# A change to a kernel

A Trainium2 kernel in raw Bass. Each change is traced through the code before it is run; then its result is given, and at the end why.

## The kernel

This version passes the check below. Parts that the changes do not touch are left out, as marked.

~~~python
import concourse.bass as bass
from concourse import mybir
ALU = mybir.AluOpType
ACT = mybir.ActivationFunctionType
AX = mybir.AxisListType
# ... lines 6 to 11 stand in the diff
CTX = 77
KC = D // P
CH = S // QUAD
# ... lines 15 to 17 left out
NT = (CTX + LANES - 1) // 2
# ... lines 19 to 21 left out
BACK = 64
PICK = 7
KR = BACK + NT
RUN = CH * (CTX + 1)
SEG = CH * (NT + LANES)
TILES = B * S // P
TOK = B * S
E = 16
G = 4
I = 128
MS = 2
# ... lines 33 to 39 stand in the diff
PW = 3 * B * XW // PICK
DUMP = 2 * TOK
# ... lines 42 to 45 left out
GT = 8
LAG = 2
# ... lines 48 to 50 left out
def build(nc, x, ctx, gate_w, gate_b, we1, be1, we2, be2, we3, be3, ws1, bs1, ws2, bs2, ws3, bs3, out):
# ... lines 52 to 54 left out
        return nc.alloc_psum_tensor(name, shape, dt)
    def sem(name):
# ... lines 57 to 67 stand in the diff
    def place(name, shape, dt=F32, at=None):
        cursor = top if at is None else at
        off = cursor[0]
        cursor[0] = off + size(shape, dt)
        assert cursor[0] <= nc.sbuf_usable_end, (name, cursor[0])
        return nc.alloc_sbuf_tensor_at(name, shape, dt, offset=off)
    ident = place("ident", [P, P])
# ... lines 75 to 77 left out
    sm = place("sm", [P, 10, CH])
# ... lines 79 to 87 left out
    xk = place("xk", [P, TILES, XW])
    w13_at = top[0]
    w13 = place("w13", [P, KC, E, WD])
    w2_at = top[0]
    w2 = place("w2", [P, E, WD])
    cost = place("cost", [P, CTX, CH], at=[w2_at])
    sw1 = place("sw1", [P, KC, MS * I])
    sw3 = place("sw3", [P, KC, MS * I])
    sw2 = place("sw2", [P, MS, D])
    sb1 = place("sb1", [P, MS])
# ... lines 98 to 104 stand in the diff
    ids = place("ids", [P, TILES])
    slot = place("slot", [P, 2, TILES], I32)
    wt = place("wt", [P, 2, TILES])
    etab = place("etab", [P, SLOT_TILES], I32)
    first_row = place("first_row", [P, E])
    lanes = place("lanes", [P, 8])
    landed = place("landed", [P, 8], I32)
    fill_row = place("fill_row", [P, E], I32)
    idx = place("idx", [P, 8], I32)
# ... lines 114 to 117 left out
    ctx_mean = place("ctx_mean", [CTX, B])
    low = top[0]
# ... lines 120 to 126 stand in the diff
    split_row = (split_at - r_at) // (4 * W)
    M = place("M", [P, NT, W])
    cst = place("cst", [P, NT, W])
    f_at = top[0]
    F = place("F", [P, NT, W])
    v_at = top[0]
    V = place("V", [P, NT + 1, W], BF16)
    A = place("A", [P, NT + 1, W], BF16)
    raw_at = top[0]
    raw = place("raw", [P, 2, NT, CH])
    xT = place("xT", [P, 2, KC, 4, P])
# ... lines 138 to 146 stand in the diff
    pick = place("pick", [CTX, KR], BF16, at=[pick_at])
    assert pick_at + size([CTX, KR], BF16) <= raw_at
    inv = place("inv", [P, CTX, CH], at=[f_at])
    rest = place("rest", [P, CTX, CH], at=[m_at])
    cursor = [low]
# ... lines 152 to 175 left out
    mask = place("mask", [P, 2, NT, CH], BF16, at=[r_at])
    maskU = place("maskU", [P, KR, CH], BF16, at=[raw_at])
    maskT = place("maskT", [KR, TILES, P], BF16, at=[m_at])
    cursor = [low]
# ... lines 180 to 183 left out
    gs, gk, gp = (place(n, [P, GT, G], at=cursor) for n in ("gs", "gk", "gp"))
# ... lines 185 to 222 stand in the diff
    back = [place(f"back{g}", [P, 4, 2, D], at=cursor) for g in range(2)]
    assert cursor[0] <= prev_at
    back += [place("back2", [P, 4, 2, D], at=[low]), place("back3", [P, 4, 2, D], at=[r_at])]
    assert low + size([P, 4, 2, D], F32) <= r_at
    cursor = [w13_at]
    back += [place(f"back{g}", [P, 4, 2, D], at=cursor) for g in range(4, 8)]
    psT = [[ps(f"psT{h}{c}", [P, 4, P]) for c in range(KC)] for h in range(2)]
    psD = [ps(f"psD{h}", [P, 4, P]) for h in range(2)]
    psC = [ps(f"psC{i}", [P, 512]) for i in range(2)]
    psA = [psC[c][:, 0:B * CTX] for c in range(KC)]
    psM = psD[1][:, :, :].rearrange("p a b -> p (a b)")[:, 0:B * CTX]
    psS = psC[0][:, 384:384 + CTX]
    psG = psC[0][:, 464:464 + E]
    psW = psD[0][:, 0, 0:KC * E].rearrange("p (c e) -> p c e", c=KC)
    psQ = psC[1][0:CTX, 0:B * E].rearrange("i (b e) -> i b e", b=B)
    psL = psD[0][:, :, :].rearrange("p a b -> p (a b)").rearrange("p (t e) -> p t e", e=E)
# ... lines 239 to 245 stand in the diff
    def ys(u):
        return (ys_near, ys_far)[u % 8 // 4][:, u % 4, :]
    spare = psD[0][:, :, :].rearrange("p a b -> p (a b)")
# ... lines 249 to 258 left out
    def live(i, c):
        return not isinstance(i, int) or 0 <= 8 * i + c < SLOT_TILES
    def head(i, c):
        return isinstance(i, int) and 8 * i + c < 0
# ... lines 263 to 329 left out
    biases_loaded = sem("biases_loaded")
    expert_weights_loaded = sem("expert_weights_loaded")
    filled = sem("filled")
    fill_ready = sem("fill_ready")
# ... lines 334 to 347 left out
    ids_staged = sem("ids_staged")
# ... lines 349 to 364 left out
    x_gated = sem("x_gated")
# ... lines 366 to 378 stand in the diff
    silu_done = sem("silu_done")
# ... lines 380 to 385 left out
    etab_ready = sem("etab_ready")
    shared_small = sem("shared_small")
    tail_in = [sem(f"tail_in{i}") for i in range(8)]
# ... lines 389 to 394 stand in the diff
    passed = sem("passed")
# ... lines 396 to 400 left out
    def ends_out(b, lo, hi):
        at = PAD + b * (QUAD * RUN - PAD) + CH * lo
        dst = bass.AP(tensor=cost_skew.tensor, offset=at, ap=[[RUN, QUAD], [HALF + 2 * PAD * b, 2], [1, (hi - lo) * CH]])
# ... lines 404 to 427 left out
        return bass.AP(tensor=t, offset=lo * CH, ap=[[CTX * CH, P], [(CTX - hi - lo) * CH, 2], [1, (hi - lo) * CH]])
    with nc.Block() as block:
        @block.sync
        def _(sp):
            sp.dma_start(ctx_sb[:, :, :], ctx.rearrange("b i d -> i b d")).then_inc(ctx_loaded, 16)
            for g in range(4):
                sp.dma_start(xk[:, 8 * g:8 * g + 8, 0:D], x_rows[:, 8 * g:8 * g + 8, :]).then_inc(x_loaded[g], 16)
# ... lines 435 to 468 left out
            sp.dma_start(gb[:, :], gate_b.partition_broadcast(P)).then_inc(shared_small, 16)
# ... lines 470 to 476 stand in the diff
                sp.dma_start(mask_skew[:, :, lo:hi, :].rearrange("p s t k -> p s (t k)"),
                             mask[:, :, lo:hi, :].rearrange("p s t k -> p s (t k)")).then_inc(mask_out, 16)
                for rows in MASK_READS:
                    if rows[0] == lo:
                        sp.wait_ge(mask_out, 16 * (part + 1))
                        for h in range(2 if lo else 1):
                            for b in range(B):
                                sp.dma_start(*mask_rows(b, h, *rows)).then_inc(mask_in, 16)
            sp_row = [sp.alloc_register(f"sp_row{u}") for u in range(8)]
            sp.wait_ge(fill_rows_ready, 1)
# ... lines 487 to 502 stand in the diff
            sp.wait_ge(spare_filled, 16 * SPARE_TILES)
            sp.wait_ge(filled, 16 * E)
            sp.wait_ge(scattered[0], 32 * (GT - LAG) * (TILES // GT))
            sp.wait_ge(scattered[1], 32 * LAG * (TILES // GT))
            for u in range(8):
                load_slots(0, u)
            with sp.Fori(1, SLOT_TILES // 8) as i:
# ... lines 510 to 520 left out
            sp.wait_ge(h_ready, 2 * EARLY)
            for g in range(4):
                load_results(g)
            sp.wait_ge(y_done, SLOT_TILES)
            for g in range(4, 8):
                load_results(g)
            for g in range(7):
                sp.wait_ge(combined, g + 1)
                sp.dma_start(out_rows[:, 4 * g:4 * g + 4, :], xk[:, 4 * g:4 * g + 4, 0:D]).then_inc(out_done, 16)
            for j in range(2):
                sp.wait_ge(z_used, 2 * 7 + j + 1)
                sp.dma_start(out_rows[:, 28 + 2 * j:30 + 2 * j, :], xk[:, 28 + 2 * j:30 + 2 * j, 0:D]).then_inc(out_done, 16)
            for u in range(8):
                sp.wait_ge(res_out[u], 16 * len(range(u, SLOT_TILES, 8)))
            sp.wait_ge(out_done, 16 * 9)
        @block.gpsimd
        def _(pool):
            pool.memset(zeros[:, :], 0.0).then_inc(zeros_ready, 1)
            pool.memset(ident[:, :], 0.0).then_inc(pool_step, 1)
            pool.memset(ones[:, :], 1.0)
            pool.memset(eps[:, :], EPS)
            pool.memset(tiny[:, :], 1e-30).then_inc(fill_ready, 1)
            pool.memset(mean_w[:, :], 1.0 / D).then_inc(const_ready, 1)
            pool.wait_ge(pool_step, 1)
            pool.affine_select(out=ident[:, :], in_=ident[:, :], compare_op=ALU.not_equal, fill=1.0, base=0,
                               pattern=[[-1, P]], channel_multiplier=1).then_inc(const_ready, 1)
# ... lines 547 to 551 left out
            pool.affine_select(out=before[:, :], in_=before[:, :], compare_op=ALU.is_gt, fill=0.0, base=0,
                               pattern=[[1, P]], channel_multiplier=-1).then_inc(const_ready, 1)
            pool.affine_select(out=low_e[:, :, :], in_=low_e[:, :, :], compare_op=ALU.is_gt, fill=0.0, base=0,
                               pattern=[[1, G], [-1, G]], channel_multiplier=0).then_inc(const_ready, 1)
# ... lines 556 to 559 left out
            pool.iota(first_row[:, :], [[RG, E]], base=0, channel_multiplier=0,
                      allow_small_or_imprecise_dtypes=True).then_inc(const_ready, 1)
            for n, (lo, each) in enumerate(((0, TOK // (P // 2)), (P // 2, P // (P // 2)))):
                pool.wait_ge(const_ready, 7 + n)
                pool.iota(base_e[lo:lo + P // 2, :], [[each, E]], base=0, channel_multiplier=0,
                          allow_small_or_imprecise_dtypes=True).then_inc(const_ready, 1)
            pool.wait_ge(const_ready, 9)
            pool.iota(ids[:, :], [[2, TILES]], base=0, channel_multiplier=2 * TILES,
# ... lines 568 to 575 stand in the diff
            pool.tensor_copy(ctx_rest[:, :, :], ctx_sb[:, :, :])
            pool.tensor_copy(ctx_split[:, 0, :, 0:D], ctx_sb[:, :, :]).then_inc(split_step, 1)
# ... lines 578 to 588 left out
            for lo, hi, base, step in ((0, BACK, 0, -1), (BACK, KR, 1 - CTX, 1)):
                pool.affine_select(out=pick[:, lo:hi], in_=pick[:, lo:hi], compare_op=ALU.not_equal, fill=1.0, base=base,
                                   pattern=[[step, hi - lo]], channel_multiplier=1).then_inc(pick_ready, 1)
# ... lines 592 to 607 left out
            pool.iota(tile_no[:, :], [[1, SLOT_TILES]], base=0, channel_multiplier=0,
                      allow_small_or_imprecise_dtypes=True).then_inc(tables_ready, 1)
# ... lines 610 to 615 stand in the diff
            h_by = {9: 1, 28: 4, 42: 6, 47: 7, 48: 8, 54: 9, 56: 10, 62: 11}
            z_by = {19: 1, 34: 3, 35: 4, 50: 5, 51: 6, 58: 7, 60: 8}
# ... lines 618 to 624 stand in the diff
                        pool.wait_ge(gathered, gathered_by[k])
                    if k in turned_by:
# ... lines 627 to 629 left out
                    if k in h_by:
                        pool.wait_ge(h_ready, h_by[k])
# ... lines 632 to 640 stand in the diff
                                             ALU.mult)
            ins.then_inc(diag_ready, 1)
            def send(i, u):
                pool.wait_ge(y_read, 8 * i + u + 1)
                if not isinstance(i, int) or 8 * i + u + 4 <= SLOT_TILES:
                    pool.wait_ge(h_done, 8 * i + u + 4)
# ... lines 647 to 657 left out
        def _(act):
# ... lines 659 to 661 left out
            for c in range(KC):
                act.activation(ctxT[:, c, :, :].rearrange("p b i -> p (b i)"), psA[c], ACT.Copy,
                               scale=2.0).then_inc(ctxT_ready, 1)
# ... lines 665 to 674 left out
            def inverse_std(h):
                s = slice(CH // 2 * h, CH // 2 * (h + 1))
                act.wait_ge(var_ready, h + 1)
                act.activation(sm[:, 3, s], sm[:, 2, s], ACT.Ln).then_inc(log_ready, 1)
                act.wait_ge(log_ready, h + 1)
                act.activation(sm[:, 1, s], sm[:, 3, s], ACT.Exp, scale=-0.5).then_inc(std_ready, 1)
            def scaled(n):
                act.wait_ge(dist_ready, n + 1)
                act.wait_ge(norm_ready, n // 4 + 1)
                for k in range(4 * n, 4 * n + 4):
                    ins = act.activation(cost[:, :, k], psD[n % 2][:, k % 4, 0:CTX], ACT.Identity,
                                         scale=sm[:, 1, k:k + 1], bias=sm[:, 9, k:k + 1])
# ... lines 687 to 689 left out
            act.activation(gwT[:, :, :], psW, ACT.Copy).then_inc(gate_ready, 1)
            copy_turned(1)
            act.wait_ge(aa_spread, 1)
            act.activation(aa_row[:, :], psS, ACT.Copy).then_inc(row_ready, 1)
# ... lines 694 to 701 left out
            for part in range(len(PARTS)):
# ... lines 703 to 707 left out
                act.activation(r, c, ACT.Ln, bias=tiny[:, :]).then_inc(logged, 1)
                act.wait_ge(logged, part + 1)
                act.activation(r, r, ACT.Exp, scale=-0.5).then_inc(inverted, 1)
            def skewed(part):
                lo, hi = PARTS[part]
                act.wait_ge(cost_in[part], 32)
                act.activation(cst[:, lo:hi, 1:W].rearrange("p t (s k) -> p t s k", s=2),
                               raw[:, :, lo:hi, :].rearrange("p s t k -> p t s k"), ACT.Copy).then_inc(cst_ready, 1)
# ... lines 716 to 722 left out
            def mean_rows(lo, hi):
                for T in range(lo, hi):
                    if T >= 2:
                        act.wait_ge(x_mean_step, T - 1)
                    act.activation(psC[0][:, T % 2 * D:T % 2 * D + D], xk[:, T, 0:D], ACT.Copy, scale=-1.0 / D,
                                   accum_out=xk[:, T, XM:XW]).then_inc(x_mean_step, 1)
# ... lines 729 to 736 left out
            act.activation(ctx_sb[:, :, 0:E], psQ, ACT.Copy, scale=-0.5).then_inc(ctx_gate_read, 1)
# ... lines 738 to 742 left out
            for n in range(PICK):
                act.wait_ge(ctx_picked, n + 1)
                act.activation(ctx_parts[:, :, :, :].rearrange("r s b d -> r (s b d)")[:, PW * n:PW * n + PW],
                               psC[n % 2][0:KR, 0:PW], ACT.Copy).then_inc(picks_copied, 1)
# ... lines 747 to 751 left out
            act.activation(xk[:, :, D:XM], psL, ACT.Copy).then_inc(x_gate_ready, 1)
# ... lines 753 to 755 left out
            act.activation(minus[:, :], ident[:, :], ACT.Copy, scale=-1.0).then_inc(minus_ready, 1)
            act.activation(bs2_rows[0:1, :], bs2b[0:1, :], ACT.Copy)
            act.activation(bs2_part[:, 0, :], bs2b[:, :], ACT.Copy).then_inc(bs2_step, 1)
            act.wait_ge(bs2_left, 1)
            act.activation(bs2_rows[QUAD:QUAD + 1, :], psB[QUAD:QUAD + 1, :], ACT.Copy)
            act.activation(bs2_part[:, 1, :], psB, ACT.Copy).then_inc(bs2_step, 1)
            act.wait_ge(bs2_left, 2)
            act.activation(bs2_rows[2 * QUAD:2 * QUAD + 1, :], psB[2 * QUAD:2 * QUAD + 1, :],
                           ACT.Copy).then_inc(bs2_split, 1)
# ... lines 765 to 767 left out
            def mask_turns(g):
                act.wait_ge(mask_turned, g + 1)
                act.activation(maskT[:, GT * g + 4:GT * g + 8, :].rearrange("i t p -> i (t p)"),
# ... lines 771 to 777 stand in the diff
                act.activation(x2T[:, n // 2, :, lo:lo + 2 * P],
# ... lines 779 to 786 stand in the diff
            def shared_silu_half(g, m):
                act.wait_ge(h_ready, 2 * g + m + 1)
                if g >= 2:
                    act.wait_ge(z_ready, 2 * (g if g == 6 else g - 1))
                act.activation(silu[:, silu_half(g), m, :], psT[m][0][:, :, :].rearrange("p a b -> p (a b)"), ACT.Silu,
                               bias=sb1[:, m:m + 1]).then_inc(silu_ready, 1)
            def squares(*Ts):
                for T in Ts:
# ... lines 795 to 799 left out
                    act.activation(square[:, T % 2, :], xk[:, T, 0:D], ACT.Square, bias=xk[:, T, XM:XW],
                                   accum_out=sm[:, 2, T:T + 1]).then_inc(squared2, 1)
# ... lines 802 to 805 left out
            for g in range(TILES // GT):
# ... lines 807 to 809 left out
                act.activation(sm[:, 3, s], sm[:, 2, s], ACT.Ln, scale=1.0 / D, bias=eps[:, :]).then_inc(log2_ready, 1)
                act.wait_ge(log2_ready, g + 1)
                act.activation(sm[:, 1, s], sm[:, 3, s], ACT.Exp, scale=-0.5).then_inc(std2_ready, 1)
                squares(n, n + 1)
                exponentials(g)
                for pair in range(GT // 2):
# ... lines 816 to 824 stand in the diff
                else:
# ... lines 826 to 836 left out
            def act_step_of(i, c):
                q = 8 * i + c
                if live(i, c + 2):
# ... lines 840 to 842 left out
                    if not head(i, c - 2):
# ... lines 844 to 852 stand in the diff
                    if not head(i, c - 2):
                        act.wait_ge(gated, q - 1)
                    act.activation(sg[:, c % 2, :], psH[c % 4][:, 0:P], ACT.Silu,
                                   bias=w13f[:, bass.ds(e + D, 1)]).then_inc(silu_done, 1)
            act.wait_ge(etab_ready, 1)
            act.wait_ge(expert_weights_loaded, 112)
            pipeline(act, act_step_of)
            def scale_rows(g, *ws):
                act.wait_ge(tail_in[g], 16)
                for w in ws:
                    for T in range(4 * g, 4 * g + 4):
                        ins = act.activation(back[g][:, T % 4, w, :], back[g][:, T % 4, w, :], ACT.Copy,
                                             scale=wt[:, w, T:T + 1])
# ... lines 866 to 871 left out
            for u in range(4, 8):
                act.wait_ge(res_out[u], 16 * len(range(u, SLOT_TILES, 8)))
# ... lines 874 to 879 left out
        def _(pe):
            pe.wait_ge(const_ready, 2)
            pe.wait_ge(ctx_loaded, 16)
            for c in range(KC):
                for b in range(B):
                    mm = pe.transpose(psC[c][:, b * CTX:(b + 1) * CTX], ctx_sb[:, b, c * P:(c + 1) * P],
                                      ident[0:CTX, 0:CTX])
            mm.then_inc(ctx_turned, 1)
            pe.wait_ge(weights_loaded, 16)
            for c in range(KC):
                mm = pe.transpose(psW[:, c, :], gw[:, c * P:(c + 1) * P], ident[0:E, 0:E])
            mm.then_inc(gate_turned, 1)
            def centre():
                pe.wait_ge(ctxT_ready, KC)
                for c in range(KC):
                    mm = pe.matmul(psM, mean_w[:, :], ctxT[:, c, :, :].rearrange("p b i -> p (b i)"),
                                   start=(c == 0), stop=(c == KC - 1))
                mm.then_inc(mean_spread, 1)
                pe.wait_ge(squares_ready, KC)
                for b in range(B):
                    for c in range(KC):
                        mm = pe.matmul(psS[QUAD * b:QUAD * b + QUAD, :], ones[:, :], ctx_sq[:, c, b, :],
                                       start=(c == 0), stop=(c == KC - 1))
                mm.then_inc(aa_spread, 1)
# ... lines 904 to 907 left out
            def turn(n):
# ... lines 909 to 912 left out
                for c in range(KC):
                    for k in range(4):
                        mm = pe.transpose(psT[h][c][:, k, :], xk[:, 4 * n + k, c * P:(c + 1) * P], ident[:, :])
                mm.then_inc(turned, 1)
            def distances(n):
# ... lines 918 to 924 left out
                for k in range(4):
                    for b in range(B):
                        for c in range(KC):
                            mm = pe.matmul(psD[h][QUAD * b:QUAD * b + QUAD, k, 0:CTX],
                                           xT[:, h, c, k, QUAD * b:QUAD * b + QUAD], ctxT[:, c, b, :],
                                           start=(c == 0), stop=(c == KC - 1))
                mm.then_inc(dist_ready, 1)
# ... lines 932 to 939 left out
            for c in range(KC):
                mm = pe.matmul(psG, mean_w[:, :], gwT[:, c, :], start=(c == 0), stop=(c == KC - 1))
            mm.then_inc(gate_mean, 1)
            pe.wait_ge(gate_centred, 1)
            for b in range(B):
                for c in range(KC):
                    mm = pe.matmul(psQ[:, b, :], ctxT[:, c, b, :], gwT[:, c, :], start=(c == 0), stop=(c == KC - 1))
            mm.then_inc(ctx_gated, 1)
            def turn_nat(n):
                if n >= 2:
                    pe.wait_ge(nat_copied, n - 1)
                for c in range(KC):
                    for k in range(4):
                        mm = pe.transpose(psT[n % 2][c][:, k, :], xk[:, 4 * n + k, c * P:(c + 1) * P], ident[:, :])
                mm.then_inc(nat_turned, 1)
            def gate(n):
                pe.wait_ge(nat_copied, n + 1)
                for k in range(4):
                    for c in range(KC):
                        mm = pe.matmul(psL[:, 4 * n + k, :], xT[:, n % 2, c, k, :], gwT[:, c, :],
                                       start=(c == 0), stop=(c == KC - 1))
                mm.then_inc(x_gated, 1)
# ... lines 962 to 995 left out
            def turn_mask(T):
                dst = turned_bank(T // GT, T % GT // 4)[:, T % 4 * P:(T % 4 + 1) * P]
                pe.transpose(dst[0:BACK, :], maskU[:, 0:BACK, T], identb[:, :])
                mm = pe.transpose(dst[BACK:KR, :], maskU[:, BACK:KR, CH - 1 - T], identb[:, :])
                if T % GT == GT - 1:
                    mm.then_inc(mask_turned, 1)
            for T in range(2 * GT):
                turn_mask(T)
            def gather(T):
# ... lines 1005 to 1014 left out
                for part in range(3):
                    for b in range(B):
                        mm = pe.matmul(bank[QUAD * b:QUAD * b + QUAD, :], maskT[:, T, QUAD * b:QUAD * b + QUAD],
# ... lines 1018 to 1029 stand in the diff
                out_ = psR[:, GT * g:GT * g + GT, :]
                pe.matmul(out_, before[:, :], ohb[:, GT * g:GT * g + GT, :], start=True, stop=False)
                pe.matmul(out_, onesb[:, :], base_e[:, :].unsqueeze(1).to_broadcast([P, GT, E]), start=False, stop=False)
                if g:
                    pe.matmul(out_, onesb[:, :], prevb[:, g, :].unsqueeze(1).to_broadcast([P, GT, E]),
                              start=False, stop=False)
                for t in range(GT - 1):
                    later = GT - 1 - t
                    mm = pe.matmul(psR[:, GT * g + t + 1:GT * g + GT, :], onesb[:, :],
                                   ohb[:, GT * g + t, :].unsqueeze(1).to_broadcast([P, later, E]),
                                   start=False, stop=(t == GT - 2))
                mm.then_inc(ranked, 1)
            def shared_h_part(g, m, w):
# ... lines 1043 to 1051 left out
                for c in range(KC):
                    mm = pe.matmul(psT[m][w][:, :, :].rearrange("p a b -> p (a b)"),
                                   (sw1, sw3)[w][:, c, m * P:(m + 1) * P], x2T[:, g, c, :],
                                   start=(c == 0), stop=(c == KC - 1))
                if w:
                    mm.then_inc(h_ready, 1)
# ... lines 1058 to 1060 left out
            def shared_z_tile(g, j, u):
# ... lines 1062 to 1071 left out
                for m in range(MS):
                    mm = pe.matmul(z, silu[:, silu_half(g), m, (2 * j + u) * P:(2 * j + u + 1) * P], sw2[:, m, :],
                                   start=False, stop=(g < 7 and m == MS - 1))
                if g == 7:
# ... lines 1076 to 1078 left out
                    for w in range(2):
                        mm = pe.matmul(z, diag[:, w, 2 * j + u, :], back[7][:, 2 * j + u, w, :],
                                       start=False, stop=(w == 1))
                if u:
                    mm.then_inc(z_ready, 1)
# ... lines 1084 to 1131 left out
            pe.matmul(psN, onesb[:, :], prevb[:, TILES // GT, :], start=True, stop=True).then_inc(counted, 1)
            pe.wait_ge(x2T_ready, TILES // 2)
            warm_up(4, psD[0])
            for g in range(TILES // GT - 1, EARLY + AHEAD):
                shared_h(g, 0)
                shared_h(g, 1)
                shared_z(g - 1)
# ... lines 1139 to 1154 stand in the diff
                        pe.wait_ge(gated, q - 3)
# ... lines 1156 to 1162 stand in the diff
                if live(i, c - 2):
                    e = expert(pe, pe_expert, c - 2)
                    pe.wait_ge(gated, q - 1)
                    if not head(i, c - 4):
                        pe.wait_ge(y_read, q - 3)
                    pe.matmul(psY[c % 2], hgT[:, (c - 2) % 4, :], w2f[:, bass.ds(e, D)],
                              start=True, stop=True).then_inc(y_done, 1)
            pe.wait_ge(etab_ready, 1)
# ... lines 1171 to 1175 left out
            pe.wait_ge(y_read, SLOT_TILES)
# ... lines 1177 to 1182 left out
        def _(dve):
# ... lines 1184 to 1193 left out
            def variance(s, ready):
# ... lines 1195 to 1200 left out
                dve.tensor_scalar(sm[:, 2, s], sm[:, 6, s], 1.0 / D, EPS, ALU.mult, ALU.add).then_inc(ready, 1)
# ... lines 1202 to 1214 left out
            def norms(h):
# ... lines 1216 to 1220 left out
                dve.tensor_tensor(sm[:, 9, s], sm[:, 6, s], t, ALU.mult).then_inc(norm_ready, 1)
# ... lines 1222 to 1229 left out
            dve.tensor_copy(identb[:, :], ident[:, :]).then_inc(parts_ready, 1)
# ... lines 1231 to 1419 left out
            def shared_add(g):
                for j in range(2):
                    n = 2 * g + j
                    dve.wait_ge(z_ready, n + 1)
                    pair = xk[:, 2 * n:2 * n + 2, 0:D]
# ... lines 1425 to 1488 left out
            def place_rows(g):
# ... lines 1490 to 1492 left out
                link(dve.tensor_tensor(prod_s[:, :, :, :], psR[:, s, :].unsqueeze(1).to_broadcast(two), oh[:, :, s, :],
                                       ALU.mult))
# ... lines 1495 to 1501 stand in the diff
            dve.wait_ge(x_gate_ready, 1)
# ... lines 1503 to 1506 left out
            for g in range(TILES // GT):
# ... lines 1508 to 1516 left out
                dve.tensor_tensor(sm[:, 4, s], xk[:, s, XM], sm[:, 1, s], ALU.mult).then_inc(norm2_ready, 1)
# ... lines 1518 to 1548 left out
            dve.tensor_scalar(jump[:, :], te[:, :], -float(P), float(RG), ALU.mult, ALU.add)
            link(dve.tensor_tensor_scan(tend[:, :], one_e[:, :], te[:, :], 0.0, ALU.mult, ALU.add))
# ... lines 1551 to 1556 stand in the diff
            shared_act_half(TILES // GT - 1, 0)
            link(dve.tensor_reduce(tmp[:, 0:SLOT_TILES], passed_e[:, :, :], AX.X, ALU.add))
            shared_act_half(TILES // GT - 1, 1)
            dve.tensor_scalar(etab[:, :], tmp[:, 0:SLOT_TILES], float(E - 1), float(WD), ALU.min, ALU.mult)
# ... lines 1561 to 1567 stand in the diff
            for g in range(TILES // GT, EARLY + AHEAD):
                shared_act_half(g, 0)
# ... lines 1570 to 1572 left out
            def dve_step_of(i, c):
                q = 8 * i + c
                if live(i, c - 3):
# ... lines 1576 to 1580 left out
                    dve.tensor_tensor(ys(r), psY[r % 2], b2f[:, bass.ds(e, D)],
                                      ALU.add).then_inc(y_read, 1)
                if live(i, c + 2):
# ... lines 1584 to 1586 left out
                    if not head(i, c - 2):
                        dve.wait_ge(h_done, q - 1)
# ... lines 1589 to 1599 stand in the diff
                        dve.wait_ge(y_done, q - 3)
# ... lines 1601 to 1607 stand in the diff
            parts_of = (0, 2, 4, 6, 8, 9, 10)
            def combine(g, w):
                rows = xk[:, 4 * g:4 * g + 4, 0:D]
                if g in whole or (g and w):
                    dve.wait_ge(scaled_rows, parts_of[g] - 1 + w)
                    ins = dve.tensor_tensor(rows, back[g][:, :, w, :], rows, ALU.add)
# ... lines 1614 to 1623 left out
            def shared_add_half(g, j):
                n = 2 * g + j
                dve.wait_ge(z_ready, n + 1)
                pair = xk[:, 2 * n:2 * n + 2, 0:D]
# ... lines 1628 to 1670 left out
~~~

## The check

Each version is built for the chip and then run in the instruction-level simulator with its race detector on. The run must end, and the outputs must be finite and agree with the reference within bounds. A version can fail by a data race, a semaphore race, a deadlock, NaN or inf, wrong values, a read of memory that it has not written, or a refusal by the build. The simulator fills memory that was never written with NaN and refuses most reads of bytes that still belong to an earlier tile.

## Change 1, to the kernel above

~~~diff
--- before.py
+++ after.py
@@ -6,6 +6,7 @@
 F32 = mybir.dt.float32
 BF16 = mybir.dt.bfloat16
 I32 = mybir.dt.int32
+U16 = mybir.dt.uint16
 P = 128
 QUAD = 32
 B, S, D = 4, 1024, 256
@@ -33,7 +34,8 @@
 SLOT_TILES = (2 * TOK + E * (P - 1)) // P
 SPARE_TILES = 16
 RG = TOK + P
-ROW = D + 2
+HALF_ROW = D + 16
+ROW = HALF_ROW
 WD = D + 2
 XW = D + E + 1
 XM = D + E
@@ -57,11 +59,12 @@
         return nc.alloc_semaphore(name)
     cost_skew = nc.dram_tensor("cost_skew", (2 * P * RUN + 4 * LANES * CH,), F32, kind="Internal").ap()
     mask_skew = nc.dram_tensor("mask_skew", (P, 2, NT + LANES, CH), BF16, kind="Internal").ap()
-    slot_rows = nc.dram_tensor("slot_rows", (E * RG + SPARE_TILES * P, ROW), F32, kind="Internal").ap()
+    slot_rows = nc.dram_tensor("slot_rows", (2 * (E * RG + SPARE_TILES * P), HALF_ROW), U16, kind="Internal").ap()
     results = nc.dram_tensor("results", (DUMP, D), F32, kind="Internal").ap()
+    slot_pairs = slot_rows.rearrange("(s h) q -> s (h q)", h=2)
     top = [(nc.sbuf_base + 63) // 64 * 64]
     def size(shape, dt):
-        n = 2 if dt is BF16 else 4
+        n = 2 if dt in (BF16, U16) else 4
         for k in shape[1:]:
             n *= k
         return (n + 31) // 32 * 32
@@ -98,7 +101,7 @@
     sb3 = place("sb3", [P, MS])
     gwT = place("gwT", [P, KC, E])
     gb = place("gb", [P, E])
-    fill = place("fill", [P, ROW])
+    fill = place("fill", [P, 2 * HALF_ROW], U16)
     before = place("before", [P, P], BF16)
     onesb = place("onesb", [P, P], BF16)
     base_e = place("base_e", [P, E], BF16)
@@ -120,7 +123,7 @@
     ends = place("ends", [P, 2, NT, CH])
     r_at = top[0]
     R = place("R", [P, NT + 1, W])
-    top[0] = r_at + 13504
+    top[0] = r_at + 12224
     m_at = top[0]
     split_at = m_at - size([CTX, 3, B, XW], BF16)
     ctx_split = place("ctx_split", [CTX, 3, B, XW], BF16, at=[split_at])
@@ -138,9 +141,9 @@
     ctx_sb = place("ctx_sb", [CTX, B, D])
     ctx_rest = place("ctx_rest", [CTX, B, D])
     ctxT = place("ctxT", [P, KC, B, CTX])
-    top[0] = max(top[0], m_at + 82336)
+    aa_row = place("aa_row", [P, CTX])
+    top[0] = max(top[0], m_at + 83968)
     front_end = top[0]
-    aa_row = place("aa_row", [P, CTX])
     ctx_parts = place("ctx_parts", [KR, 3, B, XW], BF16)
     root = place("root", [P, CTX, CH], at=[v_at])
     pick_at = v_at + size([P, CTX, CH], F32)
@@ -185,38 +188,41 @@
     r1, r2 = (place(n, [P, GT], at=cursor) for n in ("r1", "r2"))
     slotf = place("slotf", [P, 2, GT], at=cursor)
     te, tend, one_e, jump = (place(n, [P, E], at=cursor) for n in ("te", "tend", "one_e", "jump"))
+    tile_no = place("tile_no", [P, SLOT_TILES], at=cursor)
+    tile_row = place("tile_row", [P, SLOT_TILES], at=cursor)
+    rowtab = place("rowtab", [P, SLOT_TILES], I32, at=cursor)
+    rowf = place("rowf", [P, SLOT_TILES], at=cursor)
+    prevb = place("prevb", [P, TILES // GT + 1, E], BF16, at=cursor)
     assert cursor[0] <= r_at
     jumps = place("jumps", [P, SLOT_TILES, E], at=[low])
     cursor = [r_at]
     prod_s, prod_w = (place(n, [P, 2, GT, E], at=cursor) for n in ("prod_s", "prod_w"))
+    norm_at = cursor[0]
     passed_e = place("passed_e", [P, SLOT_TILES, E], at=cursor)
+    norm = place("norm", [P, 4, D], at=[norm_at])
     tmp = place("tmp", [P, 512], at=cursor)
     square = tmp[:, :].rearrange("p (two d) -> p two d", two=2)
-    tile_no = place("tile_no", [P, SLOT_TILES], at=cursor)
-    tile_row = place("tile_row", [P, SLOT_TILES], at=cursor)
     sg = place("sg", [P, 2, P], at=cursor)
     hgT = place("hgT", [P, 4, P], at=cursor)
-    rowtab = place("rowtab", [P, SLOT_TILES], I32, at=cursor)
-    rowf = place("rowf", [P, SLOT_TILES], at=cursor)
     assert cursor[0] <= m_at
     w_now = place("w_now", [P, 4, KC, 2 * I], at=[m_at])
     assert size([P, 4, KC, 2 * I], F32) <= size([KR, TILES, P], BF16)
     cursor = [m_at + size([KR, TILES, P], BF16)]
     stage_at = cursor[0]
-    stage = place("stage", [P, TILES, ROW], at=cursor)
+    stage = place("stage", [P, TILES, 2, HALF_ROW], U16, at=cursor)
+    stage_ids = stage[:, :, 0, D:D + 4].bitcast(F32)
     prev_at = cursor[0]
-    prevb = place("prevb", [P, TILES // GT + 1, E], BF16, at=cursor)
     x2T_at = cursor[0]
     x2T = place("x2T", [P, TOK // 512, KC, 512], at=cursor)
-    diag = place("diag", [P, 2, 4, P], at=[x2T_at + 4 * size([P, KC, 512], F32)])
+    diag = place("diag", [P, 2, 4, P], at=[x2T_at + 5 * size([P, KC, 512], F32)])
     silu_at = cursor[0]
     silu = place("silu", [P, 2, MS, 512], at=cursor)
     assert cursor[0] <= front_end, (cursor[0], front_end)
     ys_far = place("ys_far", [P, 4, D], at=[silu_at])
     b2 = place("b2", [P, E, WD], at=[prev_at])
     cursor = [stage_at]
-    xs = place("xs", [P, 8, ROW], at=cursor)
-    xsT = place("xsT", [P, 4, KC, P], at=cursor)
+    xsT = place("xsT", [P, 8, KC, P], at=cursor)
+    slot_ids = place("slot_ids", [P, 8, 2], at=cursor)
     ys_near = place("ys_near", [P, 4, D], at=cursor)
     assert cursor[0] <= prev_at
     cursor = [cursor[0]]
@@ -239,7 +245,6 @@
     psR = psD[1][:, :, :].rearrange("p a b -> p (a b)").rearrange("p (t e) -> p t e", e=E)
     psN = psC[0][:, 0:E]
     psB = psC[1][:, 0:D]
-    psX = [psD[h][:, 0:2, :].rearrange("p a b -> p (a b)") for h in range(2)]
     psH = [psT[0][h][:, 0:2, :].rearrange("p a b -> p (a b)") for h in range(2)] + [psC[h][:, 0:2 * P] for h in range(2)]
     psY = [psT[1][h][:, 0:2, :].rearrange("p a b -> p (a b)") for h in range(2)]
     psZ = [[psT[1][j][:, :, :].rearrange("p a b -> p (a b)") for j in range(2)], [psC[j][:, :] for j in range(2)]]
@@ -366,13 +371,13 @@
     x_gate_ready = sem("x_gate_ready")
     spare_filled = sem("spare_filled")
     staged = sem("staged")
+    normed = sem("normed")
+    row_pads = sem("row_pads")
     h_ready = sem("h_ready")
     silu_ready = sem("silu_ready")
     act_ready = sem("act_ready")
     z_ready = sem("z_ready")
     z_used = sem("z_used")
-    x_turned = sem("x_turned")
-    xT_copied = sem("xT_copied")
     h_done = sem("h_done")
     w_act = sem("w_act")
     w_dve = sem("w_dve")
@@ -389,6 +394,7 @@
     scattered = [sem(f"scattered{late}") for late in range(2)]
     split_step = sem("split_step")
     xs_loaded = [sem(f"xs_loaded{i}") for i in range(8)]
+    ids_loaded = [sem(f"ids_loaded{i}") for i in range(8)]
     res_out = [sem(f"res_out{i}") for i in range(8)]
     zeros_ready = sem("zeros_ready")
     bs2_loaded = sem("bs2_loaded")
@@ -470,7 +476,7 @@
             sp.dma_start(bs2b[:, :], bs2.partition_broadcast(P)).then_inc(bs2_loaded, 16)
             sp.wait_ge(fill_ready, 3)
             for n in range(SPARE_TILES):
-                sp.dma_start(slot_rows[E * RG + n * P:E * RG + (n + 1) * P, :], fill[:, :]).then_inc(spare_filled, 16)
+                sp.dma_start(slot_pairs[E * RG + n * P:E * RG + (n + 1) * P, :], fill[:, :]).then_inc(spare_filled, 16)
             for part, lo in enumerate(MASK_CUTS):
                 hi = NT if part == 0 else MASK_CUTS[part - 1]
                 sp.wait_ge(mask_ready, part + 1)
@@ -487,16 +493,21 @@
             for e in range(E):
                 sp.reg_load(sp_row[e % 4], fill_row[0:1, e:e + 1])
                 at = sp.snap(sp_row[e % 4], min_val=e * RG, max_val=e * RG + TOK)
-                sp.dma_start(slot_rows[bass.ds(at, P), :], fill[:, :]).then_inc(filled, 16)
+                sp.dma_start(slot_pairs[bass.ds(at, P), :], fill[:, :]).then_inc(filled, 16)
             sp.wait_ge(h_ready, 2 * 4)
-            sp.dma_start(b2[:, :, 0:D], be2.partition_broadcast(P)).then_inc(biases_loaded, 16)
+            sp.dma_start(b2[:, 0:E - 1, 0:D], be2[0:E - 1, :].partition_broadcast(P)).then_inc(biases_loaded, 16)
+            sp.wait_ge(h_ready, 2 * 5)
+            sp.dma_start(b2[:, E - 1:E, 0:D], be2[E - 1:E, :].partition_broadcast(P)).then_inc(biases_loaded, 16)
             def load_slots(i, u):
                 if u % 4 == 0:
                     load_four(sp, sp_row, rowtab, i, u)
-                at = sp.snap(sp_row[u % 8], min_val=0, max_val=E * RG + (SPARE_TILES - 1) * P)
-                sp.dma_start(xs[:, u, :], slot_rows[bass.ds(at, P), :]).then_inc(xs_loaded[u], 16)
+                at = sp.snap(sp_row[u % 8], min_val=0, max_val=2 * (E * RG + (SPARE_TILES - 1) * P))
+                rows = slot_rows[bass.ds(at, 2 * P), :]
+                sp.dma_start_transpose(xsT[:, u, :, :].bitcast(U16), rows[:, 0:D]).then_inc(xs_loaded[u], 16)
+                sp.dma_start(slot_ids[:, u, :].bitcast(U16), rows.rearrange("(s h) q -> s h q", h=2)[:, 0, D:D + 4]
+                             ).then_inc(ids_loaded[u], 16)
             def load_later(i, u):
-                sp.wait_ge(x_turned, 8 * i + u - 7)
+                sp.wait_ge(h_done, 8 * i + u - 7)
                 sp.wait_ge(id_copied, 8 * i + u - 7)
                 load_slots(i, u)
             sp.wait_ge(etab_ready, 1)
@@ -568,8 +579,9 @@
                       allow_small_or_imprecise_dtypes=True).then_inc(const_ready, 1)
             pool.iota(ramp[:, :], [[1, QUAD]], base=0, channel_multiplier=0,
                       allow_small_or_imprecise_dtypes=True).then_inc(ramp_ready, 1)
-            pool.memset(fill[:, 0:D], 0.0).then_inc(fill_ready, 1)
-            pool.iota(fill[:, D:ROW], [[1, 2]], base=DUMP, channel_multiplier=1,
+            pool.memset(fill[:, :].bitcast(F32), 0.0).then_inc(fill_ready, 1)
+            pool.wait_ge(fill_ready, 2)
+            pool.iota(fill[:, D:D + 4].bitcast(F32), [[1, 2]], base=DUMP, channel_multiplier=1,
                       allow_small_or_imprecise_dtypes=True).then_inc(fill_ready, 1)
             pool.memset(pick[:, :], 0.0).then_inc(pick_ready, 1)
             pool.wait_ge(ctx_loaded, 16)
@@ -610,6 +622,9 @@
             pool.wait_ge(tables_ready, 1)
             pool.iota(tile_row[:, :], [[P, SLOT_TILES]], base=0, channel_multiplier=1,
                       allow_small_or_imprecise_dtypes=True).then_inc(tables_ready, 1)
+            pool.memset(stage[:, :, 0, D + 4:HALF_ROW], 0).then_inc(row_pads, 1)
+            pool.memset(stage[:, :, 1, D:HALF_ROW], 0).then_inc(row_pads, 1)
+            pool.wait_ge(row_pads, 2)
             gathered_by = {1: 15, 2: 17, 3: 18, 5: 20, 14: 23, 16: 25, 17: 26, 21: 28, 30: 30, 31: 31, 32: 32}
             turned_by = {6: 5, 8: 6, 10: 7, 12: 8, 22: 9, 23: 10, 25: 11, 27: 12, 36: 13, 38: 14, 39: 15, 41: 16}
             ranked_by = {13: 2, 29: 3, 43: 4}
@@ -618,7 +633,7 @@
             for T in range(TILES):
                 if T % GT == 0:
                     pool.wait_ge(routed, T // GT + 1)
-                    pool.wait_ge(staged, T + GT)
+                    pool.wait_ge(staged, (T + GT) // 2)
                 for w in range(2):
                     k = 2 * T + w
                     if k in gathered_by:
@@ -632,9 +647,10 @@
                     if k in z_by:
                         pool.wait_ge(z_ready, z_by[k])
                     pool.indirect_dma_start(
-                        out=slot_rows, out_offset=bass.IndirectOffsetOnAxis(ap=slot[:, w, T:T + 1], axis=0),
-                        in_=stage[:, T, :], in_offset=None).then_inc(scattered[T % GT // (GT - LAG)], 16)
+                        out=slot_pairs, out_offset=bass.IndirectOffsetOnAxis(ap=slot[:, w, T:T + 1], axis=0),
+                        in_=stage[:, T, :, :].rearrange("p h q -> p (h q)"), in_offset=None).then_inc(scattered[T % GT // (GT - LAG)], 16)
             pool.wait_ge(etab_ready, 1)
+            pool.wait_ge(h_ready, 2 * 6)
             for w in range(2):
                 for u in range(4):
                     ins = pool.tensor_scalar(diag[:, w, u, :], ident[:, :], wt[:, w, TILES - 4 + u:TILES - 3 + u], None,
@@ -771,7 +787,7 @@
                                turned_bank(g, 1), ACT.Copy).then_inc(maskT_act, 1)
             mask_turns(0)
             act.wait_ge(const_ready, CONSTS)
-            act.activation(stage[:, :, D:D + 1], ids[:, :].unsqueeze(2), ACT.Copy).then_inc(ids_staged, 1)
+            act.activation(stage_ids[:, :, 0:1], ids[:, :].unsqueeze(2), ACT.Copy).then_inc(ids_staged, 1)
             def turned2(n):
                 act.wait_ge(x2_turned, n + 1)
                 lo = n % 2 * 2 * P
@@ -779,8 +795,16 @@
                                psD[0][:, :, :].rearrange("p (c u) t -> p c (u t)", c=KC),
                                ACT.Copy).then_inc(x2T_ready, 1)
             def stage_tile(T):
-                act.activation(stage[:, T, 0:D], xk[:, T, 0:D], ACT.Identity, scale=sm[:, 1, T:T + 1],
-                               bias=sm[:, 4, T:T + 1]).then_inc(staged, 1)
+                if T % 2 == 0 and T >= 4:
+                    act.wait_ge(staged, T // 2 - 1)
+                act.activation(norm[:, T % 4, :], xk[:, T, 0:D], ACT.Identity, scale=sm[:, 1, T:T + 1],
+                               bias=sm[:, 4, T:T + 1]).then_inc(normed, 1)
+            def stage_halves(n):
+                act.wait_ge(normed, 2 * n + 2)
+                at = n % 2 * 2
+                act.activation(stage[:, 2 * n:2 * n + 2, :, 0:D],
+                               norm[:, at:at + 2, :].bitcast(U16).rearrange("p t (d h) -> p t h d", h=2),
+                               ACT.Copy).then_inc(staged, 1)
             def exponentials(g):
                 act.wait_ge(shifted, g + 1)
                 act.activation(orig[:, GT * g:GT * g + GT, :], t1[:, :, :], ACT.Exp).then_inc(expd, 1)
@@ -816,9 +840,11 @@
                     stage_tile(GT * g + 2 * pair)
                     if pair:
                         turned2(GT // 2 * g + pair - 1)
+                        stage_halves(GT // 2 * g + pair - 1)
                     stage_tile(GT * g + 2 * pair + 1)
                     if pair == 1:
                         squares(n + 2)
+                stage_halves(GT // 2 * g + GT // 2 - 1)
                 turned2(GT // 2 * g + GT // 2 - 1)
                 if g == 0:
                     mask_turns(2)
@@ -844,9 +870,6 @@
                         act.wait_ge(h_done, q - 1)
                     act.activation(w_now[:, (c + 2) % 4, 1, :], w13f[:, bass.ds(E * WD + e, 2 * I)],
                                    ACT.Copy).then_inc(w_act, 1)
-                    act.wait_ge(x_turned, q + 3)
-                    act.activation(xsT[:, (c + 2) % 4, :, :].rearrange("p c t -> p (c t)"),
-                                   psX[c % 2], ACT.Copy).then_inc(xT_copied, 1)
                 if live(i, c):
                     e = expert(act, act_expert, c)
                     act.wait_ge(h_done, q + 1)
@@ -1018,12 +1041,12 @@
                                        ctx_parts[:, part, b, :], start=(part == 0), stop=(part == 2))
                 mm.then_inc(gathered, 1)
             def turn2(n):
-                pe.wait_ge(staged, 2 * n + 2)
+                pe.wait_ge(normed, 2 * n + 2)
                 if n:
                     pe.wait_ge(x2T_ready, n)
                 for u in range(2):
                     for c in range(KC):
-                        mm = pe.transpose(psD[0][:, 2 * c + u, :], stage[:, 2 * n + u, c * P:(c + 1) * P], ident[:, :])
+                        mm = pe.transpose(psD[0][:, 2 * c + u, :], norm[:, (2 * n + u) % 4, c * P:(c + 1) * P], ident[:, :])
                 mm.then_inc(x2_turned, 1)
             def ranks(g):
                 pe.wait_ge(oh_ready, g + 1)
@@ -1139,16 +1162,8 @@
             pe_expert = [pe.alloc_register(f"pe_expert{u}") for u in range(8)]
             def pe_step_of(i, c):
                 q = 8 * i + c
-                if live(i, c + 2):
-                    r = c + 2
-                    pe.wait_ge(xs_loaded[r % 8], 16 * (i + r // 8 + 1))
-                    if not head(i, c):
-                        pe.wait_ge(xT_copied, q + 1)
-                    for k in range(KC):
-                        mm = pe.transpose(psX[r % 2][:, k * P:(k + 1) * P], xs[:, r % 8, k * P:(k + 1) * P], ident[:, :])
-                    mm.then_inc(x_turned, 1)
                 if live(i, c):
-                    pe.wait_ge(xT_copied, q + 1)
+                    pe.wait_ge(xs_loaded[c % 8], 16 * (i + c // 8 + 1))
                     pe.wait_ge(w_act, q + 1)
                     pe.wait_ge(w_dve, q + 1)
                     if not head(i, c - 4):
@@ -1156,7 +1171,7 @@
                     for lo in (0, I):
                         for k in range(KC):
                             mm = pe.matmul(psH[c % 4][:, lo:lo + P], w_now[:, c % 4, k, lo:lo + I],
-                                           xsT[:, c % 4, k, :], start=(k == 0), stop=(k == KC - 1))
+                                           xsT[:, c % 8, k, :], start=(k == 0), stop=(k == KC - 1))
                     mm.then_inc(h_done, 1)
                 if live(i, c + 1) and (c + 1) % 4 == 0:
                     load_four(pe, pe_expert, etab, i, c + 1)
@@ -1495,7 +1510,7 @@
                 link(dve.tensor_reduce(slotf[:, :, :], prod_s[:, :, :, :], AX.X, ALU.add))
                 if g == 0:
                     dve.wait_ge(ids_staged, 1)
-                dve.tensor_copy(stage[:, s, D + 1:ROW], slotf[:, 0, :].unsqueeze(2))
+                dve.tensor_copy(stage_ids[:, s, 1:2], slotf[:, 0, :].unsqueeze(2))
                 dve.tensor_copy(slot[:, :, s], slotf[:, :, :]).then_inc(routed, 1)
             dve.wait_ge(shared_small, 96)
             dve.wait_ge(const_ready, CONSTS)
@@ -1551,6 +1566,7 @@
             link(weigh(TILES // GT - 1))
             sq = [P, SLOT_TILES, E]
             dve.wait_ge(tables_ready, 2)
+            dve.wait_ge(staged, TILES // 2)
             link(dve.tensor_tensor(passed_e[:, :, :], tend[:, :].unsqueeze(1).to_broadcast(sq),
                                    tile_no[:, :].unsqueeze(2).to_broadcast(sq), ALU.is_le))
             start(dve.tensor_tensor(jumps[:, :, :], passed_e[:, :, :], jump[:, :].unsqueeze(1).to_broadcast(sq), ALU.mult))
@@ -1561,7 +1577,7 @@
             shared_add(TILES // GT - 2)
             link(dve.tensor_reduce(rowf[:, :], jumps[:, :, :], AX.X, ALU.add))
             link(dve.tensor_tensor(rowf[:, :], rowf[:, :], tile_row[:, :], ALU.add))
-            dve.tensor_copy(rowtab[:, :], rowf[:, :]).then_inc(etab_ready, 1)
+            dve.tensor_scalar(rowtab[:, :], rowf[:, :], 2.0, None, ALU.mult).then_inc(etab_ready, 1)
             link(dve.tensor_scalar(te[:, 0:8], lanes[:, :], tend[:, E - 1:E], -3.5, ALU.add, ALU.add))
             link(dve.tensor_scalar(te[:, 0:8], te[:, 0:8], 0.125, ROUND, ALU.mult, ALU.add))
             dve.tensor_scalar(landed[:, :], te[:, 0:8], -ROUND, 16.0, ALU.add, ALU.mult).then_inc(landed_ready, 1)
@@ -1589,11 +1605,11 @@
                     dve.tensor_copy(w_now[:, (c + 2) % 4, 0, :], w13f[:, bass.ds(e, 2 * I)]).then_inc(w_dve, 1)
                 if live(i, c):
                     e = expert(dve, dve_expert, c)
-                    dve.wait_ge(xs_loaded[c % 8], 16 * (i + c // 8 + 1))
+                    dve.wait_ge(ids_loaded[c % 8], 16 * (i + c // 8 + 1))
                     if not head(i, c - 8):
                         dve.wait_ge(res_out[c % 8], 16 * (i + c // 8))
-                    dve.scalar_tensor_tensor(out=idx[:, c % 8:c % 8 + 1], in0=xs[:, c % 8, D + 1:ROW],
-                                             scalar=rowf[:, bass.ds(q, 1)], in1=xs[:, c % 8, D:D + 1],
+                    dve.scalar_tensor_tensor(out=idx[:, c % 8:c % 8 + 1], in0=slot_ids[:, c % 8, 1:2],
+                                             scalar=rowf[:, bass.ds(q, 1)], in1=slot_ids[:, c % 8, 0:1],
                                              op0=ALU.not_equal, op1=ALU.add).then_inc(id_copied, 1)
                     dve.wait_ge(silu_done, q + 1)
                     if not head(i, c - 4):
@@ -1601,7 +1617,7 @@
                     dve.scalar_tensor_tensor(out=hgT[:, c % 4, :], in0=psH[c % 4][:, P:2 * P],
                                              scalar=w13f[:, bass.ds(e + D + 1, 1)], in1=sg[:, c % 2, :],
                                              op0=ALU.add, op1=ALU.mult).then_inc(gated, 1)
-            dve.wait_ge(biases_loaded, 16)
+            dve.wait_ge(biases_loaded, 32)
             dve.wait_ge(expert_weights_loaded, 112)
             pipeline(dve, dve_step_of)
             whole = (1, 2, 3, 4)
~~~

### Trace

1. Hunks in order.
   - Constants: U16 added; HALF_ROW = 272; ROW now equals HALF_ROW.
   - DRAM: `slot_rows` becomes U16 half rows, with the `slot_pairs` view; `size` knows U16. `fill` becomes [P, 544] U16.
   - Layout: R span 13504 to 12224; front end floor 82336 to 83968; `aa_row` moves inside it. `tile_no`, `tile_row`, `rowtab`, `rowf` and `prevb` move below r_at. New `norm` overlaps `passed_e`; `stage` becomes U16 halves; `diag` shifts one chunk; `xs` is replaced by an 8-slot `xsT` plus `slot_ids`; psX is gone.
   - Semaphores: `normed`, `row_pads`, `ids_loaded` in; `x_turned`, `xT_copied` out.
   - SP: fills through pairs, b2 in two DMAs, slots by DMA transpose.
   - Pool: fill, pad memsets, staged count halved, scatter through pairs, wait before diag.
   - ACT: stage in two steps, xsT copies removed. PE: turn2 reads norm, slot transposes removed.
   - DVE: ids view, staged wait, doubled rowtab, ids_loaded, biases_loaded 32.

2. Does the half-row format rebuild the floats? `norm...bitcast(U16).rearrange("p t (d h) -> p t h d", h=2)` puts low halves in half 0 and high halves in half 1. ScalarE computes in fp32, and integers up to 65535 are exact there. The transpose reads 256 half rows by 256 columns, so partition p of chunk c gets at column 2s+h the half h of element c*128+p of row s. Viewed as F32 that is xsT[p, c, s], the layout that the matmul reads. Values agree.

3. Is the DMA transpose legal? The dtype is 2 bytes, it is issued from SP, the destination is SBUF, and both dimensions are multiples of 16. The row pitch is 544 = 17*32 bytes; slot u begins at u*2048 from an aligned base. The Trainium skill (DMA page) requires HWDGE, an SBUF destination, 2-byte data and 32-byte alignment. It also warns that two transposing streams corrupt each other; here only SP transposes, and the printed Pool DMA is a plain scatter. It lists bf16 and fp16 as examples and does not speak of uint16 or a register row offset.

4. Row numbers. `rowtab` = 2*rowf; `at` has maximum 2*(E*RG+15*P) and takes 256 half rows, ending at the last row of the tensor. `rowf` stays unscaled and is compared with slot_ids column 1, which holds unscaled slotf. `slot` indexes `slot_pairs`. The units are consistent.

5. Fill. The F32 memset covers 272 words; `wait_ge(fill_ready, 2)` needs both the tiny and fill memsets, and the iota brings 3. SP waits 3. The iota writes bytes 512 to 519 only. Closed.

6. Norm ring. stage_tile(4) waits staged 1, so stage_halves(0) has read slots 0 and 1. PE also reads them: turned2(0), which waits x2_turned 1, stands in pair 1, before stage_tile(4) in pair 2. At T = 8, the group end ran turned2(3). In the middle, T = 18 needs turn2(7); turned2(7) ended group 1. T = 30 waits staged 14 and follows turned2(13). turn2 waits normed 2n+2. Every reuse is covered.

7. `passed_e` spans r_at+2048 to 7104, over norm (2048 to 6144). DVE waits staged 16, closing the ACT reads. What closes PE's turn2(15)? `tend` comes from te, whose counts are the psN result; psN's matmul stands before `pe.wait_ge(x2T_ready, TILES // 2)`, so turn2(15) has to precede it in PE's program. The skill's tensor page says that MATMULs complete in program order. The counted wait itself is not printed, but psN cannot be used without it. tmp begins at 7104, clear of norm. Norm's overlap with mask closes because the ACT gather and mask-turn phase follows mask_in, which follows mask_out.

8. Could the DVE staged wait deadlock? Counted already requires normed 32; stage_halves(15) follows stage_tile(31) on ACT with only that wait. No cycle.

9. Space of this region: 2048 + 5056 (79 tiles) + 2048 + 1024 + 2048 = 12224, exactly the new span, so the assert holds. Stage is 34816 bytes from m_at+8192, ending 43008; x2T ends 75776, silu 83968, equal to the new floor. For R, W = 65, so R fits 12224 while NT is at most 46; LANES is not printed. The fit with 47*260 = 12220 at LANES 16 is suggestive, though no line settles it.

10. The moved tables below r_at: back2 occupies low to low+8192 and may load while spare tiles still read rowf. Printed members alone give oh 4096, orig 2048, t1 512, gs/gk/gp 384, r1/r2 64, slotf 64, te group 256, sum 7424, if all share that cursor; tile_no, tile_row and rowtab add 960, so rowf begins at 8384 or later. That is outside back2. Jumps ends at 5056, before the tables and prevb.

11. b2 is 16512 bytes from x2T_at; chunks are 4096. The first DMA ends at 15480, within chunk 3: h_ready 8 covers it. The last expert reaches 128 bytes into chunk 4: h_ready 10 covers that. DVE waits 32. `diag` occupies chunk 5 (20480 on): Pool waits h_ready 12. Reachable? The scatter at k = 62 already needs 11, and shared_h(g, 1) follows shared_h(g, 0) in PE's loop before the expert pipeline.

12. Slot ring. Tile q reuses xsT slot u after h_done q-7, when tile q-8's matmuls completed, and slot_ids after id_copied q-7. PE waits xs_loaded 16*(i+1), DVE ids_loaded likewise: separate semaphores per slot and per DMA. The removed x_turned waits guarded only psX and xs, which are gone; w_now keeps its h_done waits, psH its gated wait. xsT overlays stage; SP waits for all scatters first.

13. Pool's pad memsets run before any routed wait, over bytes m_at+8192 to 43008 that the front end used as M, cst, F, V and A. What orders them? The old tile_no wrote R's span, so some wait precedes it, but lines 592 to 607 are left out; whether that wait also covers M through A is not visible. Pads, ids and halves are disjoint bytes, and `row_pads` 2 precedes the scatter.

14. Scatter: T = 0 waits staged 4, four pairs, eight tiles; T = 24 waits 16. Correct.

15. No printed line shows a fault. The riskiest access is the early pad memset, closed only by the unseen wait ahead of tile_no; the riskiest visible one is the transposing load into xsT, closed by `sp.wait_ge(h_done, 8 * i + u - 7)` and PE's xs_loaded wait. The forecast is a pass, with a race over the memset or a build refusal of the transpose as the residual risks.

Verdict before the run: it passes the check (chance of passing: 71 in 100).

### Result

The version passed the check. It also gave the right result on a Trainium2 chip.

## Why change 1 passed

A near version read memory that it had not written, or went out of bounds:

~~~text
RuntimeError: Attempt to read data for sbuf tensor fill_74 (id: 31) accessed memory that's potentially conflicting with
  - fill_f_75 (line 77, 
~~~

From that version to this one (the hunks that bear on the fault; 5 others are left out):

~~~diff
--- before.py
+++ after.py
@@ -37,5 +37,4 @@
 HALF_ROW = D + 16
 ROW = HALF_ROW
-ID = D // 2
 WD = D + 2
 XW = D + E + 1
@@ -103,7 +102,5 @@
     gwT = place("gwT", [P, KC, E])
     gb = place("gb", [P, E])
-    fill_at = top[0]
     fill = place("fill", [P, 2 * HALF_ROW], U16)
-    fill_f = place("fill_f", [P, ROW], at=[fill_at])
     before = place("before", [P, P], BF16)
     onesb = place("onesb", [P, P], BF16)
@@ -204,5 +201,4 @@
     passed_e = place("passed_e", [P, SLOT_TILES, E], at=cursor)
     norm = place("norm", [P, 4, D], at=[norm_at])
-    norm_halves = place("norm_halves", [P, 4, 2 * D], U16, at=[norm_at])
     tmp = place("tmp", [P, 512], at=cursor)
     square = tmp[:, :].rearrange("p (two d) -> p two d", two=2)
@@ -215,9 +211,9 @@
     stage_at = cursor[0]
     stage = place("stage", [P, TILES, 2, HALF_ROW], U16, at=cursor)
-    stage_f = place("stage_f", [P, TILES, ROW], at=[stage_at])
+    stage_ids = stage[:, :, 0, D:D + 4].bitcast(F32)
     prev_at = cursor[0]
     x2T_at = cursor[0]
     x2T = place("x2T", [P, TOK // 512, KC, 512], at=cursor)
-    diag = place("diag", [P, 2, 4, P], at=[x2T_at + 4 * size([P, KC, 512], F32)])
+    diag = place("diag", [P, 2, 4, P], at=[x2T_at + 5 * size([P, KC, 512], F32)])
     silu_at = cursor[0]
     silu = place("silu", [P, 2, MS, 512], at=cursor)
@@ -227,8 +223,5 @@
     cursor = [stage_at]
     xsT = place("xsT", [P, 8, KC, P], at=cursor)
-    xsT_halves = place("xsT_halves", [P, 8, KC, 2 * P], U16, at=[stage_at])
-    ids_at = cursor[0]
     slot_ids = place("slot_ids", [P, 8, 2], at=cursor)
-    slot_id_halves = place("slot_id_halves", [P, 8, 4], U16, at=[ids_at])
     ys_near = place("ys_near", [P, 4, D], at=cursor)
     assert cursor[0] <= prev_at
@@ -380,4 +373,5 @@
     staged = sem("staged")
     normed = sem("normed")
+    row_pads = sem("row_pads")
     h_ready = sem("h_ready")
     silu_ready = sem("silu_ready")
@@ -508,6 +504,6 @@
                 at = sp.snap(sp_row[u % 8], min_val=0, max_val=2 * (E * RG + (SPARE_TILES - 1) * P))
                 rows = slot_rows[bass.ds(at, 2 * P), :]
-                sp.dma_start_transpose(xsT_halves[:, u, :, :], rows[:, 0:D]).then_inc(xs_loaded[u], 16)
-                sp.dma_start(slot_id_halves[:, u, :], rows.rearrange("(s h) q -> s h q", h=2)[:, 0, D:D + 4]
+                sp.dma_start_transpose(xsT[:, u, :, :].bitcast(U16), rows[:, 0:D]).then_inc(xs_loaded[u], 16)
+                sp.dma_start(slot_ids[:, u, :].bitcast(U16), rows.rearrange("(s h) q -> s h q", h=2)[:, 0, D:D + 4]
                              ).then_inc(ids_loaded[u], 16)
             def load_later(i, u):
@@ -584,7 +580,7 @@
             pool.iota(ramp[:, :], [[1, QUAD]], base=0, channel_multiplier=0,
                       allow_small_or_imprecise_dtypes=True).then_inc(ramp_ready, 1)
-            pool.memset(fill_f[:, :], 0.0).then_inc(fill_ready, 1)
+            pool.memset(fill[:, :].bitcast(F32), 0.0).then_inc(fill_ready, 1)
             pool.wait_ge(fill_ready, 2)
-            pool.iota(fill_f[:, ID:ID + 2], [[1, 2]], base=DUMP, channel_multiplier=1,
+            pool.iota(fill[:, D:D + 4].bitcast(F32), [[1, 2]], base=DUMP, channel_multiplier=1,
                       allow_small_or_imprecise_dtypes=True).then_inc(fill_ready, 1)
             pool.memset(pick[:, :], 0.0).then_inc(pick_ready, 1)
@@ -627,4 +623,7 @@
             pool.iota(tile_row[:, :], [[P, SLOT_TILES]], base=0, channel_multiplier=1,
                       allow_small_or_imprecise_dtypes=True).then_inc(tables_ready, 1)
+            pool.memset(stage[:, :, 0, D + 4:HALF_ROW], 0).then_inc(row_pads, 1)
+            pool.memset(stage[:, :, 1, D:HALF_ROW], 0).then_inc(row_pads, 1)
+            pool.wait_ge(row_pads, 2)
             gathered_by = {1: 15, 2: 17, 3: 18, 5: 20, 14: 23, 16: 25, 17: 26, 21: 28, 30: 30, 31: 31, 32: 32}
             turned_by = {6: 5, 8: 6, 10: 7, 12: 8, 22: 9, 23: 10, 25: 11, 27: 12, 36: 13, 38: 14, 39: 15, 41: 16}
@@ -788,5 +788,5 @@
             mask_turns(0)
             act.wait_ge(const_ready, CONSTS)
-            act.activation(stage_f[:, :, ID:ID + 1], ids[:, :].unsqueeze(2), ACT.Copy).then_inc(ids_staged, 1)
+            act.activation(stage_ids[:, :, 0:1], ids[:, :].unsqueeze(2), ACT.Copy).then_inc(ids_staged, 1)
             def turned2(n):
                 act.wait_ge(x2_turned, n + 1)
@@ -802,5 +804,5 @@
                 at = n % 2 * 2
                 act.activation(stage[:, 2 * n:2 * n + 2, :, 0:D],
-                               norm_halves[:, at:at + 2, :].rearrange("p t (d h) -> p t h d", h=2),
+                               norm[:, at:at + 2, :].bitcast(U16).rearrange("p t (d h) -> p t h d", h=2),
                                ACT.Copy).then_inc(staged, 1)
             def exponentials(g):
@@ -1510,5 +1511,5 @@
                 if g == 0:
                     dve.wait_ge(ids_staged, 1)
-                dve.tensor_copy(stage_f[:, s, ID + 1:ID + 2], slotf[:, 0, :].unsqueeze(2))
+                dve.tensor_copy(stage_ids[:, s, 1:2], slotf[:, 0, :].unsqueeze(2))
                 dve.tensor_copy(slot[:, :, s], slotf[:, :, :]).then_inc(routed, 1)
             dve.wait_ge(shared_small, 96)
~~~

The change lets float32 and uint16 code share bytes, and sharing them is the easiest place to break. In the near version, `fill` had a second placement `fill_f` at the same offset. Pool wrote through `fill_f[:, :]` and `fill_f[:, ID:ID + 2]`, while the row DMAs read `fill[:, :]`. The message names that pair: a read of `fill_74` touches memory potentially conflicting with `fill_f_75`. So the rule, which the message shows for this DMA read, is that the simulator refuses most reads under one allocated name of bytes last written under another overlapping one.

The passing version has one placement, `fill = place("fill", [P, 2 * HALF_ROW], U16)`, and writes it through `fill[:, :].bitcast(F32)` and `fill[:, D:D + 4].bitcast(F32)`. A view keeps the same tensor. `fill_ready` 2 orders memset before iota, and SP's wait for 3 covers both.

The same pattern stood in `norm_halves`, `stage_f`, `xsT_halves` and `slot_id_halves`, and bitcasts replaced all of them. The near version stopped at `fill`, so those were not run. Likewise not run: the near version did not have the `row_pads` memsets, although the scatter reads all 544 halves of a staged row.

The trace in hindsight. Steps 2, 5, 6 and 12 carry the pass: format, fill order, norm ring, slot ring. Step 5 closed `fill` on semaphores and sizes without saying that writer and reader share one tensor, the point on which the near version fell.

False: step 3, "slot u begins at u*2048"; a slot is 2*128*4 = 1024 bytes. Step 11, "The first DMA ends at 15480"; columns stop at D, so (14*258+256)*4 = 15472. Step 11, "128 bytes into chunk 4"; the DMA ends at 15480+1024 = 16504, 120 bytes in. Those verdicts stand.

Step 13 and the mask overlap in step 7 rested on left-out lines. The simulator run met no race there, and the transpose with a register row offset built and gave right values on the chip.

To carry over. When a change makes one SBUF buffer serve two dtypes, check that every writer and reader goes through one allocated tensor and its bitcast views, because the simulator refuses most reads under a second name placed over bytes last written under the first.
